# A change to a kernel

A Trainium2 kernel in Tile for eight cores. Each change is traced through the code before it is run; then its result is given, and at the end why.

## The inputs

From the reference program:

~~~python
kernel_name = 'mk_sandwich_d1_jaxref_r8_a65bbf'
~~~

The reference program's inputs, by name, type and shape, before any split over the cores:

~~~text
L0_attn_x: bfloat16 [4, 512, 256]
L0_attn_Wq: bfloat16 [256, 256]
L0_attn_Wk: bfloat16 [256, 256]
L0_attn_Wv: bfloat16 [256, 256]
L0_attn_Wo: bfloat16 [256, 256]
L0_ffn_gate_w: bfloat16 [16, 256]
L0_ffn_expert_gate_up: bfloat16 [16, 352, 256]
L0_ffn_expert_down: bfloat16 [16, 256, 176]
L0_ffn_shared_gate_up: bfloat16 [1408, 256]
L0_ffn_shared_down: bfloat16 [256, 704]
L0_ffn_shared_gate_vec: bfloat16 [1, 256]
~~~

## The kernel

This version passes the check below.

~~~python
import numpy as np
from concourse import mybir
import concourse.bass as bass
F16 = mybir.dt.float16
BF = mybir.dt.bfloat16
F32 = mybir.dt.float32
I32 = mybir.dt.int32
ACT = mybir.ActivationFunctionType
ALU = mybir.AluOpType
EPS = 1e-5
G8 = [list(range(8))]
NT = 28
def input_shard_spec():
    return {
        "L0_attn_x": (("core_a", "core_b"), None, None),
        "L0_ffn_expert_gate_up": (("core_a", "core_b", "hbm"), None, None),
        "L0_ffn_expert_down": (("core_a", "core_b", "hbm"), None, None),
    }
def _constants():
    ident = np.eye(128, dtype=np.float32)
    perm = np.zeros((128, 256), np.float32)
    for hd in range(8):
        for d in range(16):
            perm[16 * hd + d, 32 * hd + d] = 1.0
            if d % 2 == 0:
                perm[16 * hd + d + 1, 32 * hd + 16 + d] = -1.0
            else:
                perm[16 * hd + d - 1, 32 * hd + 16 + d] = 1.0
    r = np.arange(128)
    fold = ((r[:, None] // 32 == r[None, :] // 32) & (r[:, None] % 16 == r[None, :] % 16)).astype(np.float32)
    p88 = np.zeros((128, 88), np.float32)
    for e in range(2):
        for gu in range(2):
            for t in range(22):
                p88[44 * e + 22 * gu + t, 44 * (t // 11) + 22 * e + 11 * gu + t % 11] = 1.0
    c1 = np.concatenate([perm, ident], 1)
    c2 = np.concatenate([fold, p88], 1)
    inv = 10000.0 ** (-np.arange(0, 16, 2, dtype=np.float32) / 16.0)
    ang = np.arange(512, dtype=np.float32)[:, None] * inv[None, :].astype(np.float32)
    cos, sin = np.cos(ang), np.sin(ang)
    tab = np.zeros((128, 512), np.float32)
    for p in range(128):
        d = p % 32
        tab[p] = cos[:, d // 2] if d < 16 else sin[:, (d - 16) // 2]
    by_half = []
    for h in range(2):
        m = (np.arange(128)[:, None] <= 2 * np.arange(64)[None, :] + h).astype(np.float32)
        by_half.append(np.concatenate([tab[:, h::2], m], 1))
    f = np.float16
    return c1.astype(f), c2.astype(f), tab.astype(f), np.stack(by_half).astype(f)
def kernel(tc, ins, outs):
    nc = tc.nc
    ET = mybir.EngineType
    with tc.manual_schedule(engines={ET.PE, ET.Activation, ET.DVE}):
        _body(tc, nc, ins, outs)
def _body(tc, nc, ins, outs):
    c1_np, c2_np, tab_np, hq_np = _constants()
    c1_d = nc.inline_tensor(c1_np, name="c1")
    c2_d = nc.inline_tensor(c2_np, name="c2")
    tab_d = nc.inline_tensor(tab_np, name="rope")
    hq_d = nc.inline_tensor(hq_np, name="rope_half")
    x_d = ins["L0_attn_x"]
    out_d = outs[0]
    with tc.sbuf_pool(name="sb", bufs=1) as sb, tc.sbuf_pool(name="wk", bufs=3) as wk, \
            tc.psum_pool(name="ps", bufs=1) as ps:
        def big(name):
            return ps.tile([128, 2, 512], F32, name=name, tag="big", bufs=3)
        def one(name, tag="one"):
            return ps.tile([128, 512], F32, name=name, tag=tag, bufs=1)
        nc.scalar.preload_act_table_set("natural_log_exp_and_others")
        xt = [sb.tile([128, 2, 256], BF, name="xt%d" % t) for t in range(2)]
        c1 = sb.tile([128, 384], F16, name="c1")
        c2 = sb.tile([128, 216], F16, name="c2")
        tab = sb.tile([128, 512], F16, name="tab")
        wn = {nm: sb.tile([128, 2, 256], BF, name="w" + nm) for nm in ("k", "q", "v", "o")}
        def load_x(t):
            nc.sync.dma_start(out=xt[t][:], in_=x_d[0, 256 * t:256 * t + 256, :].rearrange("(j p) d -> p j d", p=128))
        def load_w(nm, eng):
            eng.dma_start(out=wn[nm][:], in_=ins["L0_attn_W" + nm].rearrange("(b p) i -> p b i", p=128))
        load_x(0)
        nc.scalar.dma_start(out=c1[:], in_=c1_d[:, :])
        load_x(1)
        load_w("q", nc.scalar)
        load_w("k", nc.scalar)
        nc.scalar.dma_start(out=tab[:], in_=tab_d[:, :])
        load_w("v", nc.scalar)
        warm = sb.tile([128, 512], BF, name="warm")
        nc.vector.memset(warm[:], 0.0)
        pid = nc.sync.partition_id()
        h = nc.sync.snap(pid % 2)
        hq = sb.tile([128, 320], F16, name="hq")
        nc.sync.dma_start(out=hq[:], in_=hq_d[bass.ds(h, 1)].rearrange("o p c -> (o p) c"))
        dve_h = nc.vector.snap(nc.vector.partition_id() % 2)
        VA = [sb.tile([128, 2, 16, 17], F16, name="VA%d" % t) for t in range(2)]
        eps = sb.tile([128, 1], F32, name="eps")
        nc.gpsimd.memset(eps[:], EPS)
        nc.gpsimd.dma_start(out=c2[:], in_=c2_d[:, :])
        for t in range(2):
            nc.gpsimd.memset(VA[t][:, :, :, 16:17], 1.0)
        gnat = sb.tile([88, 8, 256], BF, name="gnat")
        snat = sb.tile([88, 2, 256], BF, name="snat")
        dnat = sb.tile([128, 2, 2, 176], BF, name="dnat")
        sdnat = sb.tile([128, 2, 96], BF, name="sdnat")
        xq = sb.tile([128, 2, 256], BF, name="xq")
        gw = sb.tile([17, 256], BF, name="gw")
        nc.sync.dma_start(out=snat[:], in_=ins["L0_ffn_shared_gate_up"].rearrange("(g c q) h -> c q g h", g=2, c=8)[bass.ds(pid, 1)].rearrange("o q g h -> (o q) g h"))
        nc.sync.dma_start(out=sdnat[:, :, 0:88], in_=ins["L0_ffn_shared_down"].rearrange("(hh p) (c q) -> c p hh q", p=128, c=8)[bass.ds(pid, 1)].rearrange("o p hh q -> (o p) hh q"))
        nc.gpsimd.memset(sdnat[:, :, 88:96], 0.0)
        load_w("o", nc.sync)
        nc.sync.dma_start(out=gnat[:], in_=ins["L0_ffn_expert_gate_up"].rearrange("e (q j) h -> (e q) j h", j=8))
        for e in range(2):
            nc.gpsimd.dma_start(out=dnat[:, :, e, :], in_=ins["L0_ffn_expert_down"][e].rearrange("(hh p) i -> p hh i", p=128))
        nc.gpsimd.dma_start(out=gw[0:16, :], in_=ins["L0_ffn_gate_w"][:, :])
        nc.gpsimd.dma_start(out=gw[16:17, :], in_=ins["L0_ffn_shared_gate_vec"][:, :])
        nc.sync.dma_start(out=xq[:], in_=x_d[0].rearrange("(t p g) d -> g p t d", g=2, p=128)[bass.ds(h, 1)].rearrange("o p t d -> (o p) t d"))
        GS = sb.tile([128, 16, 4, 6], BF, name="GS")
        GA = [sb.tile([128, 16, 4, 11], BF, name="GA%d" % i) for i in range(2)]
        D = [sb.tile([128, 256], BF, name="D%d" % i) for i in range(4)]
        nc.gpsimd.memset(GS[:, 8:16, :, 5], 0.0)
        dre = sb.tile([128, 2, 22, 2, 8], BF, name="dre")
        perm = c1[:, 0:256]
        ident = c1[:, 256:384]
        fold = c2[:, 0:128]
        p88 = c2[0:88, 128:216]
        mask = hq[:, 256:320]
        def rsqrt_act(var, n, name):
            lv = wk.tile([128, n], F32, name="lv_" + name)
            nc.scalar.activation(out=lv[:], in_=var, func=ACT.Ln, bias=eps[:, 0:1])
            y = wk.tile([128, n], F32, name="rs_" + name)
            nc.scalar.activation(out=y[:], in_=lv[:], func=ACT.Exp, scale=-0.5)
            return y
        def rsqrt_dve(var, name):
            v = wk.tile([128, 1], F32, name="v_" + name)
            nc.vector.tensor_scalar(out=v[:], in0=var, scalar1=EPS, scalar2=256.0, op0=ALU.add, op1=ALU.mult)
            y = wk.tile([128, 1], F32, name="y_" + name)
            nc.vector.tensor_scalar(out=y[:].bitcast(I32), in0=v[:].bitcast(I32), scalar1=-0.5, scalar2=1597463007.0, op0=ALU.mult, op1=ALU.add)
            for c in (3.0, 12.0):
                a = wk.tile([128, 1], F32, name="a_" + name)
                nc.vector.scalar_tensor_tensor(out=a[:], in0=y[:], scalar=v[:, 0:1], in1=y[:], op0=ALU.mult, op1=ALU.mult)
                y2 = wk.tile([128, 1], F32, name="y2_" + name)
                nc.vector.scalar_tensor_tensor(out=y2[:], in0=a[:], scalar=c, in1=y[:], op0=ALU.subtract, op1=ALU.mult)
                y = y2
            return y
        def stats(src, mv, name):
            bs = wk.tile([128, 6], F32, name="bs_" + name)
            nc.vector.bn_stats(out=bs[:], in_=src)
            nc.vector.bn_aggr(out=mv, in_=bs[:])
        xn = [sb.tile([128, 2, 256], F16, name="xn%d" % t) for t in range(2)]
        xnT = [sb.tile([128, 2, 256], F16, name="xnT%d" % t) for t in range(2)]
        wT = {nm: sb.tile([128, 2, 512], BF, name="wT" + nm) for nm in ("k", "q")}
        wvT = sb.tile([128, 2, 256], BF, name="wvT")
        KT = [sb.tile([128, 4, 256], F16, name="KT%d" % t) for t in range(2)]
        QT = [sb.tile([128, 4, 128], F16, name="QT%d" % t) for t in range(2)]
        mv1 = [sb.tile([128, 2, 2], F32, name="mv1_%d" % t) for t in range(2)]
        rs1 = {}
        def ln1_stats(t):
            bss = []
            for j in range(2):
                bs = wk.tile([128, 6], F32, name="bs_x", tag="bs_x", bufs=4)
                nc.vector.bn_stats(out=bs[:], in_=xt[t][:, j, :])
                bss.append(bs)
            for j, bs in enumerate(bss):
                nc.vector.bn_aggr(out=mv1[t][:, j, :], in_=bs[:])
            rs1[t] = rsqrt_act(mv1[t][:, :, 1], 2, "x%d" % t)
        def ln1_apply(t):
            for j in range(2):
                nc.vector.tensor_scalar(out=xn[t][:, j, :], in0=xt[t][:, j, :], scalar1=mv1[t][:, j, 0:1], scalar2=rs1[t][:, j:j + 1],
                                        op0=ALU.subtract, op1=ALU.mult)
        def x_transpose(t):
            xp = one("xp")
            xpv = xp[:].bitcast(F16)[:, 0:512].rearrange("p (a b) -> p a b", a=2)
            for jj in range(2):
                for hh in range(2):
                    nc.tensor.transpose(xpv[:, hh, 128 * jj:128 * jj + 128], xn[t][:, jj, 128 * hh:128 * hh + 128], ident)
            nc.vector.tensor_copy(xnT[t][:], xpv)
        def w_prep(nm):
            wp = big("wp")
            for ih in range(2):
                for b in range(2):
                    nc.tensor.matmul(wp[:, ih, 256 * b:256 * b + 256], lhsT=wn[nm][:, b, 128 * ih:128 * ih + 128], rhs=perm, start=True, stop=True)
            nc.scalar.copy(wT[nm][:, 0, :], wp[:, 0, :])
            if nm == "q":
                nc.vector.tensor_copy(wT[nm][:, 1, :], wp[:, 1, :])
            else:
                nc.scalar.copy(wT[nm][:, 1, :], wp[:, 1, :])
        def wv_prep():
            wvp = one("wvp", "two")
            wvv = wvp[:].bitcast(F16)
            for b in range(2):
                for ih in range(2):
                    nc.tensor.transpose(wvv[:, 256 * ih + 128 * b:256 * ih + 128 * b + 128], wn["v"][:, b, 128 * ih:128 * ih + 128].bitcast(F16), ident)
            nc.scalar.copy(wvT[:], wvp[:].bitcast(BF)[:, 0:512].rearrange("p (a b) -> p a b", a=2))
        def q_proj(t):
            qp = big("qp")
            for g in range(4):
                for ih in range(2):
                    nc.tensor.matmul(qp[:, g // 2, 256 * (g % 2):256 * (g % 2) + 256], lhsT=wT["q"][:, ih, 128 * g:128 * g + 128],
                                     rhs=xnT[t][:, ih, :], start=(ih == 0), stop=(ih == 1))
            QA = wk.tile([128, 4, 128], F16, name="QA")
            src = qp[:].rearrange("p b (a c g) -> p g (b a) c", a=2, g=2)[:, bass.ds(dve_h, 1)].rearrange("p o a c -> p (o a) c")
            nc.vector.tensor_tensor(out=QA[:], in0=src, in1=hq[:, 128 * t:128 * t + 128].unsqueeze(1).to_broadcast([128, 4, 128]), op=ALU.mult)
            return QA
        def q_fold(t, QA):
            qs = one("qs", "two")
            nc.tensor.matmul(qs[:], lhsT=fold, rhs=QA[:].rearrange("p a b -> p (a b)"), start=True, stop=True)
            nc.scalar.mul(QT[t][:].rearrange("p a b -> p (a b)"), qs[:], 0.25)
        def k_proj(t):
            kp = big("kp")
            for g in range(4):
                for ih in range(2):
                    nc.tensor.matmul(kp[:, g // 2, 256 * (g % 2):256 * (g % 2) + 256], lhsT=wT["k"][:, ih, 128 * g:128 * g + 128],
                                     rhs=xnT[t][:, ih, :], start=(ih == 0), stop=(ih == 1))
            for g in (1, 3):
                nc.vector.tensor_tensor(out=KT[t][:, g - 1:g + 1, :], in0=kp[:, g // 2, :].rearrange("p (a c) -> p a c", a=2),
                                        in1=tab[:, 256 * t:256 * t + 256].unsqueeze(1).to_broadcast([128, 2, 256]), op=ALU.mult)
        def v_proj(t):
            vp = big("vp")[:, 0, :]
            for j in range(2):
                for ih in range(2):
                    nc.tensor.matmul(vp[:, 256 * j:256 * j + 256], lhsT=xnT[t][:, ih, 128 * j:128 * j + 128], rhs=wvT[:, ih, :], start=(ih == 0), stop=(ih == 1))
            nc.scalar.copy(VA[t][:, :, :, 0:16], vp.rearrange("p (j h d) -> p j h d", j=2, d=16))
        def prep_shared():
            sp_ = big("sp_")
            sv, sbv = sp_[:].bitcast(F16), sp_[:].bitcast(BF)
            for hh in range(2):
                for gu in range(2):
                    nc.tensor.transpose(sv[:, 0, 256 * hh + 88 * gu:256 * hh + 88 * gu + 88], snat[:, gu, 128 * hh:128 * hh + 128].bitcast(F16), ident[0:88, 0:88])
                nc.tensor.transpose(sv[0:96, 1, 128 * hh:128 * hh + 128], sdnat[:, hh, :].bitcast(F16), ident)
            yield "P"
            for hh in range(2):
                ssrc = sbv[:, 0, 256 * hh:256 * hh + 176].rearrange("p (g q) -> p g q", g=2)
                nc.vector.tensor_copy(GS[:, :, 2 * hh:2 * hh + 2, 0:5], ssrc[:, :, 0:80].rearrange("p g (m q) -> p q g m", m=5))
                nc.vector.tensor_copy(GS[:, 0:8, 2 * hh:2 * hh + 2, 5], ssrc[:, :, 80:88].rearrange("p g q -> p q g"))
                yield "D"
            nc.vector.tensor_copy(D[3][0:96, :], sbv[0:96, 1, 0:256])
            yield "D"
        def prep_gate_up():
            gps = []
            for hh in range(2):
                gp = one("gp", "two") if hh == 0 else big("gp")[:, 0, :]
                gv = (gp[:] if hh == 0 else gp).bitcast(F16)
                for j in range(8):
                    nc.tensor.transpose(gv[:, 88 * j:88 * j + 88], gnat[:, j, 128 * hh:128 * hh + 128].bitcast(F16), p88)
                gps.append((gp[:] if hh == 0 else gp).bitcast(BF))
                yield "P"
            for grp in range(2):
                for hh in range(2):
                    src = gps[hh][:, 0:704].rearrange("p (j r e c) -> p r e j c", j=8, r=2, e=2)
                    dst = GA[grp][:, :, 2 * hh:2 * hh + 2, :].rearrange("p (e j) g t -> p e j (g t)", e=2)
                    nc.vector.tensor_copy(dst, src[:, grp])
                    yield "D"
        def prep_down():
            for hh in range(2):
                nc.gpsimd.tensor_copy(dre[:, hh], dnat[:, hh].rearrange("p e (t j) -> p t e j", j=8))
            dp = one("dp", "two")
            dv, db = dp[:].bitcast(F16), dp[:].bitcast(BF)
            for gr in range(3):
                n = (128, 128, 96)[gr]
                for hh in range(2):
                    src = dre[:, hh].rearrange("p t e j -> p (t e j)")[:, 128 * gr:128 * gr + n].bitcast(F16)
                    nc.tensor.transpose(dv[0:n, 256 * gr + 128 * hh:256 * gr + 128 * hh + 128], src, ident)
            yield "P"
            for gr in range(3):
                n = (128, 128, 96)[gr]
                nc.vector.tensor_copy(D[gr][0:n, :], db[0:n, 256 * gr:256 * gr + 256])
                yield "D"
        GSall = sb.tile([128, 8 * 16, 4, 6], BF, name="GSall")
        GAall = [sb.tile([128, 8 * 16, 4, 11], BF, name="GAall%d" % i) for i in range(2)]
        DS = sb.tile([128, 6, 256], BF, name="DS")
        DA = sb.tile([128, 8, 256], BF, name="DA")
        DB = sb.tile([128, 8, 256], BF, name="DB")
        DC = sb.tile([128, 6, 256], BF, name="DC")
        def send_weights():
            gpat = "R p c -> S p R c"
            dpat = "R (t p) f -> S (R p) t f"
            def gop(dst, src):
                return (dst[:].rearrange("p (r q) a t -> p r (q a t)", r=8), src[:].rearrange("p q a t -> p (q a t)"), gpat, dst)
            sends = [gop(GSall, GS), (DS[:], D[3][0:96, :], dpat, DS), gop(GAall[0], GA[0]), (DA[:], D[0][:], dpat, DA),
                     gop(GAall[1], GA[1]), (DB[:], D[1][:], dpat, DB), (DC[:], D[2][0:96, :], dpat, DC)]
            with tc.collective(replica_groups=G8, shared_outs=[s[3][:] for s in sends], sems=7) as cc:
                incs = [cc.remote_dma_broadcast_einops(d, s, remote_sem=cc.sems[i], repeat=pat, sizes={"p": 16} if pat is dpat else None) for i, (d, s, pat, _) in enumerate(sends)]
                for i, s in enumerate(sends):
                    cc.wait_inc(cc.sems[i], incs[i], acquire=[s[3][:]])
        def w_gu(t, k, hh):
            if t >= 22:
                return GSall[:, :, 2 * hh + k, t - 22]
            return GAall[t // 11][:, :, 2 * hh + k, t % 11]
        def w_d(t):
            if t >= 22:
                return DS[:, t - 22, :]
            return (DA, DB, DC)[t // 8][:, t % 8, :]
        WoT = sb.tile([128, 2, 256], BF, name="WoT")
        gwT = sb.tile([128, 2, 17], BF, name="gwT")
        def wo_prep():
            op_ = one("op_", "two")
            ov = op_[:].bitcast(F16)
            for b in range(2):
                for hh in range(2):
                    nc.tensor.transpose(ov[:, 256 * hh + 128 * b:256 * hh + 128 * b + 128], wn["o"][:, b, 128 * hh:128 * hh + 128].bitcast(F16), ident)
            for hh in range(2):
                nc.tensor.transpose(ov[:, 512 + 32 * hh:512 + 32 * hh + 17], gw[:, 128 * hh:128 * hh + 128].bitcast(F16), ident[0:17, 0:17])
            ob_ = op_[:].bitcast(BF)
            nc.scalar.copy(WoT[:], ob_[:, 0:512].rearrange("p (a b) -> p a b", a=2))
            nc.scalar.copy(gwT[:], ob_[:, 512:576].rearrange("p (a b) -> p a b", a=2)[:, :, 0:17])
        NB = {0: (128, 64), 1: (128, 128, 128, 64)}
        W = {0: 192, 1: 448}
        def att_scores(t, g):
            res = []
            for pr in range(2):
                sx = big("sx")
                for kb in range(len(NB[t])):
                    n = NB[t][kb]
                    for i in range(2):
                        rows = slice(64 * pr + 32 * i, 64 * pr + 32 * i + 32)
                        nc.tensor.matmul(sx[:, i, 128 * kb:128 * kb + n], lhsT=KT[kb // 2][rows, g, 128 * (kb % 2):128 * (kb % 2) + 128], rhs=QT[t][rows, g, 128 - n:128],
                                         start=True, stop=True, tile_position=(64 * pr + 32 * i, 0))
                px = wk.tile([128, 2, W[t]], BF, name="px%d" % t, tag="px%d" % t, bufs=8)
                nc.scalar.activation(out=px[:], in_=sx[:, :, 0:W[t]], func=ACT.Exp)
                res.append(px)
            return res
        def att_mask(t, pxs):
            for px in pxs:
                vx = px[:, :, W[t] - 192:W[t]].rearrange("p i (a c) -> p i a c", c=64)[:, :, 0:3:2, :]
                nc.vector.tensor_tensor(out=vx, in0=vx, in1=mask.unsqueeze(1).unsqueeze(1).to_broadcast([128, 2, 2, 64]), op=ALU.mult)
        def att_pv(t, g, pxs, po):
            nb = len(NB[t])
            for j in range(4):
                hd = 4 * g + j
                px, i = pxs[j // 2], j % 2
                for kb in range(nb):
                    n = NB[t][kb]
                    nc.tensor.matmul(po[128 - n:128, hd, 0:17], lhsT=px[:, i, 128 * kb:128 * kb + n], rhs=VA[kb // 2][:, kb % 2, hd, :],
                                     start=(kb == 0), stop=(kb == nb - 1), skip_group_check=True, tile_position=(0, 128 - n))
        x1 = [sb.tile([128, 256], F32, name="x1_%d" % t) for t in range(2)]
        x1c = [sb.tile([128, 256], F32, name="x1c_%d" % t) for t in range(2)]
        xn2T = [sb.tile([128, 2, 128], F16, name="xn2T%d" % t) for t in range(2)]
        cwsg = [sb.tile([128, 2, 128], BF, name="cwsg%d" % t) for t in range(2)]
        def rsqrt_steps(var, name, out):
            v = wk.tile([128, 1], F32, name="v_" + name)
            nc.vector.tensor_scalar(out=v[:], in0=var, scalar1=EPS, scalar2=256.0, op0=ALU.add, op1=ALU.mult)
            yield "D"
            y = wk.tile([128, 1], F32, name="y_" + name)
            nc.vector.tensor_scalar(out=y[:].bitcast(I32), in0=v[:].bitcast(I32), scalar1=-0.5, scalar2=1597463007.0, op0=ALU.mult, op1=ALU.add)
            yield "D"
            for c in (3.0, 12.0):
                a = wk.tile([128, 1], F32, name="a_" + name)
                nc.vector.scalar_tensor_tensor(out=a[:], in0=y[:], scalar=v[:, 0:1], in1=y[:], op0=ALU.mult, op1=ALU.mult)
                yield "D"
                y2 = wk.tile([128, 1], F32, name="y2_" + name)
                nc.vector.scalar_tensor_tensor(out=y2[:], in0=a[:], scalar=c, in1=y[:], op0=ALU.subtract, op1=ALU.mult)
                yield "D"
                y = y2
            out.append(y)
        def ln_steps(src, name, out):
            bs = wk.tile([128, 6], F32, name="bs_" + name)
            nc.vector.bn_stats(out=bs[:], in_=src)
            yield "D"
            mv = wk.tile([128, 2], F32, name="mv_" + name)
            nc.vector.bn_aggr(out=mv[:], in_=bs[:])
            yield "D"
            out.append(mv)
            yield from rsqrt_steps(mv[:, 1:2], name, out)
        def mid(t, po, use_exp=False):
            nm = "m%d" % t
            rc = wk.tile([128, 16], F32, name="rc")
            nc.vector.reciprocal(out=rc[:], in_=po[:, :, 16])
            yield "D"
            an = wk.tile([128, 256], F16, name="an")
            nc.vector.tensor_tensor(out=an[:].rearrange("p (h d) -> p h d", d=16), in0=po[:, :, 0:16], in1=rc[:].unsqueeze(2).to_broadcast([128, 16, 16]), op=ALU.mult)
            yield "D"
            tp = one("tp", "two")
            tv = tp[:].bitcast(F16)
            for kk in range(2):
                nc.tensor.transpose(tv[:, 128 * kk:128 * kk + 128], an[:, 128 * kk:128 * kk + 128], ident)
            yield "P"
            aT = wk.tile([128, 256], F16, name="aT")
            nc.vector.tensor_copy(aT[:], tv[:, 0:256])
            yield "D"
            wo = one("wo", "two")
            for kk in range(2):
                nc.tensor.matmul(wo[:, 0:256], lhsT=aT[:, 128 * kk:128 * kk + 128], rhs=WoT[:, kk, :], start=(kk == 0), stop=(kk == 1))
            yield "P"
            o1, o2 = [], []
            yield from ln_steps(wo[:, 0:256], "a" + nm, o1)
            mv, rs = o1
            nc.vector.scalar_tensor_tensor(out=x1[t][:], in0=wo[:, 0:256], scalar=rs[:, 0:1], in1=xq[:, t, :], op0=ALU.mult, op1=ALU.add)
            yield "D"
            yield from ln_steps(x1[t][:], "b" + nm, o2)
            mv2, rs2 = o2
            xn2 = wk.tile([128, 256], F16, name="xn2")
            nc.vector.tensor_scalar(out=xn2[:], in0=x1[t][:], scalar1=mv2[:, 0:1], scalar2=rs2[:, 0:1], op0=ALU.subtract, op1=ALU.mult)
            yield "D"
            tp = one("tp2", "two")
            tv = tp[:].bitcast(F16)
            for kk in range(2):
                nc.tensor.transpose(tv[:, 128 * kk:128 * kk + 128], xn2[:, 128 * kk:128 * kk + 128], ident)
            yield "P"
            nc.vector.tensor_copy(xn2T[t][:], tv[:, 0:256].rearrange("p (a b) -> p a b", a=2))
            yield "X"
            lg = one("lg", "two")
            for kk in range(2):
                nc.tensor.matmul(lg[:, 0:17], lhsT=xn2T[t][:, kk, :], rhs=gwT[:, kk, :], start=(kk == 0), stop=(kk == 1))
            yield "P"
            l = wk.tile([128, 17], F32, name="l")
            nc.vector.tensor_copy(l[:], lg[:, 0:17])
            yield "D"
            m8 = wk.tile([128, 8], F32, name="m8")
            nc.vector.max(out=m8[:], in_=l[:, 0:16])
            ls = wk.tile([128, 17], F32, name="ls")
            nc.vector.tensor_scalar(out=ls[:, 16:17], in0=l[:, 16:17], scalar1=-1.0, scalar2=None, op0=ALU.mult)
            yield "D"
            nc.vector.tensor_scalar(out=ls[:, 0:16], in0=l[:, 0:16], scalar1=m8[:, 0:1], scalar2=None, op0=ALU.subtract)
            e = wk.tile([128, 17], F32, name="e")
            if use_exp:
                nc.scalar.activation(out=e[:], in_=ls[:], func=ACT.Exp)
            else:
                nc.scalar.activation(out=e[:], in_=ls[:], func=ACT.Tanh, scale=0.5)
            m4 = wk.tile([128, 8], F32, name="m4")
            nc.vector.tensor_copy(m4[:, 0:4], m8[:, 0:4])
            nc.vector.memset(m4[:, 4:8], 3.0e38)
            yield "D"
            rl = wk.tile([128, 16], F32, name="rl")
            nc.vector.match_replace(out=rl[:], in_to_replace=m4[:], in_values=l[:, 0:16], imm_value=-3.0e38)
            yield "D"
            sel = wk.tile([128, 16], F32, name="sel")
            nc.vector.tensor_tensor(out=sel[:], in0=rl[:], in1=l[:, 0:16], op=ALU.not_equal)
            yield "D"
            cwx = wk.tile([128, 2, 128], F16, name="cwx")
            sg = wk.tile([128, 1], F32, name="sg")
            if use_exp:
                s1 = wk.tile([128, 1], F32, name="s1")
                nc.vector.tensor_scalar(out=s1[:], in0=e[:, 16:17], scalar1=1.0, scalar2=None, op0=ALU.add)
                yield "D"
                nc.vector.reciprocal(out=sg[:], in_=s1[:])
                ex = e
            else:
                dn = wk.tile([128, 16], F32, name="dn")
                nc.vector.tensor_scalar(out=dn[:], in0=e[:, 0:16], scalar1=-1.0, scalar2=1.0, op0=ALU.mult, op1=ALU.add)
                nc.vector.tensor_scalar(out=sg[:], in0=e[:, 16:17], scalar1=-0.5, scalar2=0.5, op0=ALU.mult, op1=ALU.add)
                yield "D"
                nc.vector.reciprocal(out=dn[:], in_=dn[:])
                yield "D"
                ex = wk.tile([128, 16], F32, name="ex")
                nc.vector.scalar_tensor_tensor(out=ex[:], in0=e[:, 0:16], scalar=1.0, in1=dn[:], op0=ALU.add, op1=ALU.mult)
            yield "D"
            nc.vector.tensor_copy(cwx[:, 1, :], sg[:].to_broadcast([128, 128]))
            w = wk.tile([128, 16], F32, name="w")
            sm = wk.tile([128, 1], F32, name="sm")
            nc.vector.scalar_tensor_tensor(out=w[:], in0=sel[:], scalar=1.0, in1=ex[:, 0:16], op0=ALU.mult, op1=ALU.mult, accum_out=sm[:])
            yield "D"
            rr = wk.tile([128, 1], F32, name="rr")
            nc.vector.reciprocal(out=rr[:], in_=sm[:])
            yield "D"
            nc.vector.tensor_scalar(out=cwx[:, 0, :].rearrange("p (e j) -> p e j", j=8), in0=w[:].unsqueeze(2).to_broadcast([128, 16, 8]), scalar1=rr[:, 0:1], scalar2=None, op0=ALU.mult)
            yield "D"
            cp = one("cp", "two")
            cv = cp[:].bitcast(F16)
            for a in (1, 0):
                nc.tensor.transpose(cv[:, 128 * a:128 * a + 128], cwx[:, a, :], ident)
            yield "P"
            nc.vector.tensor_copy(cwsg[t][:], cv[:, 0:256].rearrange("p (a b) -> p a b", a=2))
            yield "D"
            mr = wk.tile([128, 1], F32, name="mr")
            nc.vector.tensor_tensor(out=mr[:], in0=mv[:, 0:1], in1=rs[:], op=ALU.mult)
            nc.vector.tensor_scalar(out=x1c[t][:], in0=x1[t][:], scalar1=mr[:, 0:1], scalar2=None, op0=ALU.subtract)
            yield "D"
        def adv(gen, n):
            for _ in range(n):
                if next(gen, None) is None:
                    return
        def until(gen, label):
            for got in gen:
                if got == label:
                    return
        quads = [(22, 23, 24, 25), (26, 27, 0, 1)] + [tuple(range(2 + 4 * i, 6 + 4 * i)) for i in range(5)]
        def moe_up(t, qi):
            gu = big("gu")
            for k in range(2):
                for ti, tile in enumerate(quads[qi]):
                    for hh in range(2):
                        nc.tensor.matmul(gu[:, k, 128 * ti:128 * ti + 128], lhsT=w_gu(tile, k, hh), rhs=xn2T[t][:, hh, :], start=(hh == 0), stop=(hh == 1))
            return gu
        def moe_scale(t, qi, ht, h2):
            for (a, b, which) in (((0, 4, 1),), ((0, 2, 1), (2, 4, 0)))[qi] if qi < 2 else ((0, 4, 0),):
                eng = nc.vector if t == 0 and qi < 3 else nc.gpsimd
                eng.tensor_tensor(out=h2[:, a:b, :], in0=ht[:, a:b, :], in1=cwsg[t][:, which, :].unsqueeze(1).to_broadcast([128, b - a, 128]), op=ALU.mult)
        def moe_down(t, qi, h2, y):
            for ti, tile in enumerate(quads[qi]):
                nc.tensor.matmul(y[:, 0:256], lhsT=h2[:, ti, :], rhs=w_d(tile), start=(qi == 0 and ti == 0), stop=(qi == 6 and ti == 3))
        every = [sb.tile([128, 8, 256], BF, name="every%d" % t) for t in range(2)]
        def final(t, y):
            if t == 0:
                o = []
                yield from ln_steps(y[:, 0:256], "f0", o)
                mv, rs = o
            else:
                mv = wk.tile([128, 2], F32, name="mvf")
                stats(y[:, 0:256], mv[:], "f")
                rs = rsqrt_act(mv[:, 1:2], 1, "f")
            t0 = wk.tile([128, 256], F32, name="t0")
            nc.vector.tensor_scalar(out=t0[:], in0=y[:, 0:256], scalar1=mv[:, 0:1], scalar2=rs[:, 0:1], op0=ALU.subtract, op1=ALU.mult)
            yield "D"
            ob = wk.tile([128, 256], BF, name="ob", tag="ob", bufs=2)
            nc.vector.tensor_tensor(out=ob[:], in0=t0[:], in1=x1c[t][:], op=ALU.add)
            with tc.collective(replica_groups=G8, shared_outs=[every[t][:]], sems=1) as cc:
                inc = cc.remote_dma_broadcast_einops(every[t][:], ob[:], remote_sem=cc.sems[0], repeat="R p f -> S p R f")
                cc.wait_inc(cc.sems[0], inc, acquire=[every[t][:]])
            nc.sync.dma_start(out=out_d[:, :, :].rearrange("b (t p h) d -> t p b (h d)", t=2, h=2)[t],
                              in_=every[t][:].rearrange("p (b h) d -> p b (h d)", h=2))
            yield "D"
        wps = big("wps")
        for i in range(8):
            nc.tensor.matmul(wps[:, 0, :], lhsT=warm[:, 0:128], rhs=warm[:], start=True, stop=True)
        ln1_stats(0)
        ln1_stats(1)
        ln1_apply(0)
        w_prep("q")
        x_transpose(0)
        ln1_apply(1)
        w_prep("k")
        x_transpose(1)
        wv_prep()
        pS = prep_shared()
        adv(pS, 1)
        QA = q_proj(0)
        adv(pS, 3)
        k_proj(0)
        q_fold(0, QA)
        poA = one("poA")
        poA_ = poA[:].rearrange("p (h d) -> p h d", d=32)
        pA = [att_scores(0, 0)]
        v_proj(0)
        att_mask(0, pA[0])
        pA.append(att_scores(0, 1))
        QA = q_proj(1)
        att_pv(0, 0, pA[0], poA_)
        att_mask(0, pA[1])
        pA.append(att_scores(0, 2))
        k_proj(1)
        att_pv(0, 1, pA[1], poA_)
        att_mask(0, pA[2])
        q_fold(1, QA)
        pA.append(att_scores(0, 3))
        att_pv(0, 2, pA[2], poA_)
        v_proj(1)
        pB = [att_scores(1, 0)]
        att_mask(0, pA[3])
        wo_prep()
        att_pv(0, 3, pA[3], poA_)
        pG = prep_gate_up()
        adv(pG, 2)
        mA = mid(0, poA_)
        adv(mA, 2)
        adv(pG, 2)
        pB.append(att_scores(1, 1))
        adv(mA, 1)
        att_mask(1, pB[0])
        adv(pG, 2)
        adv(mA, 1)
        poB = one("poB")
        poB_ = poB[:].rearrange("p (h d) -> p h d", d=32)
        adv(mA, 1)
        att_pv(1, 0, pB[0], poB_)
        pB.append(att_scores(1, 2))
        adv(mA, 6)
        att_mask(1, pB[1])
        adv(mA, 3)
        att_pv(1, 1, pB[1], poB_)
        pB.append(att_scores(1, 3))
        pD = prep_down()
        adv(mA, 4)
        adv(pD, 1)
        adv(mA, 2)
        att_mask(1, pB[2])
        adv(pD, 3)
        send_weights()
        until(mA, "X")
        att_pv(1, 2, pB[2], poB_)
        gus = {0: moe_up(0, 0)}
        att_mask(1, pB[3])
        att_pv(1, 3, pB[3], poB_)
        adv(mA, 2)
        mB = mid(1, poB_)
        adv(mB, 2)
        gus[1] = moe_up(0, 1)
        adv(mA, 100)
        ys, h2s, hts = {}, {}, {}
        plan = {1: (1, 0, 1), 2: (1, 0, 3), 3: (0, 2, 3), 4: (0, 2, 3), 5: (0, 2, 3), 6: (1, 1, 0), 7: (1, 1, 2), 8: (0, 4, 4), 9: (1, 2, 0)}
        fplan = {10: (0, 1, 2), 11: (0, 2, 3), 12: (0, 2, 9)}
        gen = mB
        LAG = 3
        for k in range(14 + LAG):
            t, qi = k // 7, k % 7
            if k == 10:
                adv(mB, 100)
                gen = final(0, ys[0])
            p = plan.get(k, fplan.get(k, (0, 0, 0)))
            if k < 14:
                if k not in gus:
                    gus[k] = moe_up(t, qi)
                adv(gen, p[0])
                hs = wk.tile([128, 512], BF, name="hs", tag="hs", bufs=4)
                nc.scalar.activation(out=hs[:], in_=gus[k][:, 0, :], func=ACT.Silu)
                adv(gen, p[1])
                ht = wk.tile([128, 4, 128], BF, name="ht", tag="ht", bufs=5)
                nc.vector.tensor_tensor(out=ht[:].rearrange("p a b -> p (a b)"), in0=gus[k][:, 1, :], in1=hs[:], op=ALU.mult)
                adv(gen, p[2])
                hts[k] = ht
            for kk in {7: (), 8: (), 9: (7, 8, 9)}.get(k, (k,) if k < 14 else ()):
                h2s[kk] = wk.tile([128, 4, 128], BF, name="h2", tag="h2", bufs=6)
                moe_scale(kk // 7, kk % 7, hts[kk], h2s[kk])
            if k >= LAG:
                kk = k - LAG
                if kk % 7 == 0:
                    ys[kk // 7] = one("y%d" % (kk // 7), "one" if kk == 0 else "two")
                moe_down(kk // 7, kk % 7, h2s[kk], ys[kk // 7])
            if k == 13:
                nc.scalar.preload_act_table_set("natural_log_exp_and_others")
        adv(final(1, ys[1]), 100)
~~~

## The check

Each version is built for the chip and then run in the instruction-level simulator with its race detector on. The run must end, and the outputs must be finite and agree with the reference within bounds. A version can fail by a data race, a semaphore race, a deadlock, NaN or inf, wrong values, a read of memory that it has not written, or a refusal by the build. The simulator fills memory that was never written with NaN and refuses most reads of bytes that still belong to an earlier tile. Tile gives a tile its slot at its first write; tiles of one tag take their slots in the order in which the code first writes them, while other ready work may be reordered; a deadlock over slots is found when the kernel is built.

## Change 1, to the kernel above

~~~diff
--- before.py
+++ after.py
@@ -147,9 +147,9 @@
             nc.vector.bn_aggr(out=mv, in_=bs[:])
         xn = [sb.tile([128, 2, 256], F16, name="xn%d" % t) for t in range(2)]
         xnT = [sb.tile([128, 2, 256], F16, name="xnT%d" % t) for t in range(2)]
-        wT = {nm: sb.tile([128, 2, 512], BF, name="wT" + nm) for nm in ("k", "q")}
+        wT = {nm: [sb.tile([128, 512], BF, name="wT%s%d" % (nm, i)) for i in range(2)] for nm in ("k", "q")}
         wvT = sb.tile([128, 2, 256], BF, name="wvT")
-        KT = [sb.tile([128, 4, 256], F16, name="KT%d" % t) for t in range(2)]
+        KT = [[sb.tile([128, 2, 256], F16, name="KT%d%d" % (t, g)) for g in range(2)] for t in range(2)]
         QT = [sb.tile([128, 4, 128], F16, name="QT%d" % t) for t in range(2)]
         mv1 = [sb.tile([128, 2, 2], F32, name="mv1_%d" % t) for t in range(2)]
         rs1 = {}
@@ -178,11 +178,11 @@
             for ih in range(2):
                 for b in range(2):
                     nc.tensor.matmul(wp[:, ih, 256 * b:256 * b + 256], lhsT=wn[nm][:, b, 128 * ih:128 * ih + 128], rhs=perm, start=True, stop=True)
-            nc.scalar.copy(wT[nm][:, 0, :], wp[:, 0, :])
+            nc.scalar.copy(wT[nm][0][:], wp[:, 0, :])
             if nm == "q":
-                nc.vector.tensor_copy(wT[nm][:, 1, :], wp[:, 1, :])
+                nc.vector.tensor_copy(wT[nm][1][:], wp[:, 1, :])
             else:
-                nc.scalar.copy(wT[nm][:, 1, :], wp[:, 1, :])
+                nc.scalar.copy(wT[nm][1][:], wp[:, 1, :])
         def wv_prep():
             wvp = one("wvp", "two")
             wvv = wvp[:].bitcast(F16)
@@ -190,29 +190,35 @@
                 for ih in range(2):
                     nc.tensor.transpose(wvv[:, 256 * ih + 128 * b:256 * ih + 128 * b + 128], wn["v"][:, b, 128 * ih:128 * ih + 128].bitcast(F16), ident)
             nc.scalar.copy(wvT[:], wvp[:].bitcast(BF)[:, 0:512].rearrange("p (a b) -> p a b", a=2))
-        def q_proj(t):
-            qp = big("qp")
+        def proj(nm, t, out):
+            p = big(nm + "p")
             for g in range(4):
                 for ih in range(2):
-                    nc.tensor.matmul(qp[:, g // 2, 256 * (g % 2):256 * (g % 2) + 256], lhsT=wT["q"][:, ih, 128 * g:128 * g + 128],
+                    nc.tensor.matmul(p[:, g // 2, 256 * (g % 2):256 * (g % 2) + 256], lhsT=wT[nm][ih][:, 128 * g:128 * g + 128],
                                      rhs=xnT[t][:, ih, :], start=(ih == 0), stop=(ih == 1))
+                if g == 1:
+                    yield "P"
+            out.append(p)
+            yield "P"
+        def q_proj(t, out):
+            ps_ = []
+            yield from proj("q", t, ps_)
             QA = wk.tile([128, 4, 128], F16, name="QA")
-            src = qp[:].rearrange("p b (a c g) -> p g (b a) c", a=2, g=2)[:, bass.ds(dve_h, 1)].rearrange("p o a c -> p (o a) c")
+            src = ps_[0][:].rearrange("p b (a c g) -> p g (b a) c", a=2, g=2)[:, bass.ds(dve_h, 1)].rearrange("p o a c -> p (o a) c")
             nc.vector.tensor_tensor(out=QA[:], in0=src, in1=hq[:, 128 * t:128 * t + 128].unsqueeze(1).to_broadcast([128, 4, 128]), op=ALU.mult)
-            return QA
+            out.append(QA)
+            yield "D"
         def q_fold(t, QA):
             qs = one("qs", "two")
             nc.tensor.matmul(qs[:], lhsT=fold, rhs=QA[:].rearrange("p a b -> p (a b)"), start=True, stop=True)
             nc.scalar.mul(QT[t][:].rearrange("p a b -> p (a b)"), qs[:], 0.25)
         def k_proj(t):
-            kp = big("kp")
-            for g in range(4):
-                for ih in range(2):
-                    nc.tensor.matmul(kp[:, g // 2, 256 * (g % 2):256 * (g % 2) + 256], lhsT=wT["k"][:, ih, 128 * g:128 * g + 128],
-                                     rhs=xnT[t][:, ih, :], start=(ih == 0), stop=(ih == 1))
-            for g in (1, 3):
-                nc.vector.tensor_tensor(out=KT[t][:, g - 1:g + 1, :], in0=kp[:, g // 2, :].rearrange("p (a c) -> p a c", a=2),
+            ps_ = []
+            yield from proj("k", t, ps_)
+            for g in range(2):
+                nc.vector.tensor_tensor(out=KT[t][g][:], in0=ps_[0][:, g, :].rearrange("p (a c) -> p a c", a=2),
                                         in1=tab[:, 256 * t:256 * t + 256].unsqueeze(1).to_broadcast([128, 2, 256]), op=ALU.mult)
+                yield "D"
         def v_proj(t):
             vp = big("vp")[:, 0, :]
             for j in range(2):
@@ -235,25 +241,23 @@
             nc.vector.tensor_copy(D[3][0:96, :], sbv[0:96, 1, 0:256])
             yield "D"
         def prep_gate_up():
-            gps = []
+            gp = big("gp")
+            gv, gb = gp[:].bitcast(F16), gp[:].bitcast(BF)
             for hh in range(2):
-                gp = one("gp", "two") if hh == 0 else big("gp")[:, 0, :]
-                gv = (gp[:] if hh == 0 else gp).bitcast(F16)
                 for j in range(8):
-                    nc.tensor.transpose(gv[:, 88 * j:88 * j + 88], gnat[:, j, 128 * hh:128 * hh + 128].bitcast(F16), p88)
-                gps.append((gp[:] if hh == 0 else gp).bitcast(BF))
+                    nc.tensor.transpose(gv[:, hh, 88 * j:88 * j + 88], gnat[:, j, 128 * hh:128 * hh + 128].bitcast(F16), p88)
                 yield "P"
             for grp in range(2):
                 for hh in range(2):
-                    src = gps[hh][:, 0:704].rearrange("p (j r e c) -> p r e j c", j=8, r=2, e=2)
+                    src = gb[:, hh, 0:704].rearrange("p (j r e c) -> p r e j c", j=8, r=2, e=2)
                     dst = GA[grp][:, :, 2 * hh:2 * hh + 2, :].rearrange("p (e j) g t -> p e j (g t)", e=2)
                     nc.vector.tensor_copy(dst, src[:, grp])
                     yield "D"
         def prep_down():
             for hh in range(2):
                 nc.gpsimd.tensor_copy(dre[:, hh], dnat[:, hh].rearrange("p e (t j) -> p t e j", j=8))
-            dp = one("dp", "two")
-            dv, db = dp[:].bitcast(F16), dp[:].bitcast(BF)
+            dp = big("dp")[:, 0, :]
+            dv, db = dp.bitcast(F16), dp.bitcast(BF)
             for gr in range(3):
                 n = (128, 128, 96)[gr]
                 for hh in range(2):
@@ -304,20 +308,17 @@
             nc.scalar.copy(gwT[:], ob_[:, 512:576].rearrange("p (a b) -> p a b", a=2)[:, :, 0:17])
         NB = {0: (128, 64), 1: (128, 128, 128, 64)}
         W = {0: 192, 1: 448}
-        def att_scores(t, g):
-            res = []
-            for pr in range(2):
-                sx = big("sx")
-                for kb in range(len(NB[t])):
-                    n = NB[t][kb]
-                    for i in range(2):
-                        rows = slice(64 * pr + 32 * i, 64 * pr + 32 * i + 32)
-                        nc.tensor.matmul(sx[:, i, 128 * kb:128 * kb + n], lhsT=KT[kb // 2][rows, g, 128 * (kb % 2):128 * (kb % 2) + 128], rhs=QT[t][rows, g, 128 - n:128],
-                                         start=True, stop=True, tile_position=(64 * pr + 32 * i, 0))
-                px = wk.tile([128, 2, W[t]], BF, name="px%d" % t, tag="px%d" % t, bufs=8)
-                nc.scalar.activation(out=px[:], in_=sx[:, :, 0:W[t]], func=ACT.Exp)
-                res.append(px)
-            return res
+        def att_pair(t, g, pr):
+            sx = big("sx")
+            for kb in range(len(NB[t])):
+                n = NB[t][kb]
+                for i in range(2):
+                    rows = slice(64 * pr + 32 * i, 64 * pr + 32 * i + 32)
+                    nc.tensor.matmul(sx[:, i, 128 * kb:128 * kb + n], lhsT=KT[kb // 2][g // 2][rows, g % 2, 128 * (kb % 2):128 * (kb % 2) + 128], rhs=QT[t][rows, g, 128 - n:128],
+                                     start=True, stop=True, tile_position=(64 * pr + 32 * i, 0))
+            px = wk.tile([128, 2, W[t]], BF, name="px%d" % t, tag="px%d" % t, bufs=8)
+            nc.scalar.activation(out=px[:], in_=sx[:, :, 0:W[t]], func=ACT.Exp)
+            return px
         def att_mask(t, pxs):
             for px in pxs:
                 vx = px[:, :, W[t] - 192:W[t]].rearrange("p i (a c) -> p i a c", c=64)[:, :, 0:3:2, :]
@@ -516,85 +517,118 @@
         ln1_apply(0)
         w_prep("q")
         x_transpose(0)
+        w_prep("k")
         ln1_apply(1)
-        w_prep("k")
+        Q = [[], []]
+        gq = q_proj(0, Q[0])
+        adv(gq, 3)
+        wv_prep()
         x_transpose(1)
-        wv_prep()
+        gk = k_proj(0)
+        adv(gk, 2)
+        q_fold(0, Q[0][0])
+        adv(gk, 2)
+        v_proj(0)
         pS = prep_shared()
-        adv(pS, 1)
-        QA = q_proj(0)
-        adv(pS, 3)
-        k_proj(0)
-        q_fold(0, QA)
+        wo_prep()
+        P = {}
+        def S(t, i):
+            P[t, i] = att_pair(t, i // 2, i % 2)
+        def M(t, i):
+            att_mask(t, [P[t, i]])
         poA = one("poA")
         poA_ = poA[:].rearrange("p (h d) -> p h d", d=32)
-        pA = [att_scores(0, 0)]
-        v_proj(0)
-        att_mask(0, pA[0])
-        pA.append(att_scores(0, 1))
-        QA = q_proj(1)
-        att_pv(0, 0, pA[0], poA_)
-        att_mask(0, pA[1])
-        pA.append(att_scores(0, 2))
-        k_proj(1)
-        att_pv(0, 1, pA[1], poA_)
-        att_mask(0, pA[2])
-        q_fold(1, QA)
-        pA.append(att_scores(0, 3))
-        att_pv(0, 2, pA[2], poA_)
+        def PV(t, g, po):
+            att_pv(t, g, [P[t, 2 * g], P[t, 2 * g + 1]], po)
+        S(0, 0); S(0, 1)
+        adv(pS, 4)
+        S(0, 2); M(0, 0); M(0, 1)
+        gq = q_proj(1, Q[1])
+        adv(gq, 1)
+        S(0, 3)
+        PV(0, 0, poA_)
+        adv(gq, 2)
+        M(0, 2); M(0, 3)
+        S(0, 4)
+        gk = k_proj(1)
+        adv(gk, 1)
+        S(0, 5)
+        PV(0, 1, poA_)
+        M(0, 4); M(0, 5)
+        S(0, 6)
+        adv(gk, 2)
+        q_fold(1, Q[1][0])
+        S(0, 7)
+        PV(0, 2, poA_)
+        M(0, 6); M(0, 7)
+        adv(gk, 1)
+        S(1, 0)
+        PV(0, 3, poA_)
+        mA = mid(0, poA_)
+        adv(mA, 2)
+        S(1, 1)
+        adv(mA, 1)
         v_proj(1)
-        pB = [att_scores(1, 0)]
-        att_mask(0, pA[3])
-        wo_prep()
-        att_pv(0, 3, pA[3], poA_)
+        adv(mA, 2)
         pG = prep_gate_up()
-        adv(pG, 2)
-        mA = mid(0, poA_)
-        adv(mA, 2)
-        adv(pG, 2)
-        pB.append(att_scores(1, 1))
+        adv(pG, 1)
+        S(1, 2)
+        M(1, 0)
         adv(mA, 1)
-        att_mask(1, pB[0])
+        M(1, 1)
+        adv(mA, 2)
+        adv(pG, 1)
+        adv(mA, 2)
+        S(1, 3)
+        poB = one("poB")
+        poB_ = poB[:].rearrange("p (h d) -> p h d", d=32)
+        PV(1, 0, poB_)
+        adv(mA, 2)
+        M(1, 2)
         adv(pG, 2)
         adv(mA, 1)
-        poB = one("poB")
-        poB_ = poB[:].rearrange("p (h d) -> p h d", d=32)
-        adv(mA, 1)
-        att_pv(1, 0, pB[0], poB_)
-        pB.append(att_scores(1, 2))
-        adv(mA, 6)
-        att_mask(1, pB[1])
-        adv(mA, 3)
-        att_pv(1, 1, pB[1], poB_)
-        pB.append(att_scores(1, 3))
+        S(1, 4)
+        M(1, 3)
+        adv(mA, 2)
+        adv(pG, 2)
+        adv(mA, 2)
+        PV(1, 1, poB_)
+        S(1, 5)
+        M(1, 4)
+        adv(mA, 2)
         pD = prep_down()
-        adv(mA, 4)
         adv(pD, 1)
         adv(mA, 2)
-        att_mask(1, pB[2])
-        adv(pD, 3)
+        S(1, 6)
+        adv(pD, 1)
+        M(1, 5)
+        adv(mA, 2)
+        PV(1, 2, poB_)
+        S(1, 7)
+        nc.scalar.preload_act_table_set("silu_and_others")
+        adv(pD, 2)
         send_weights()
         until(mA, "X")
-        att_pv(1, 2, pB[2], poB_)
+        M(1, 6); M(1, 7)
         gus = {0: moe_up(0, 0)}
-        att_mask(1, pB[3])
-        att_pv(1, 3, pB[3], poB_)
-        adv(mA, 2)
+        PV(1, 3, poB_)
         mB = mid(1, poB_)
-        adv(mB, 2)
-        gus[1] = moe_up(0, 1)
-        adv(mA, 100)
         ys, h2s, hts = {}, {}, {}
-        plan = {1: (1, 0, 1), 2: (1, 0, 3), 3: (0, 2, 3), 4: (0, 2, 3), 5: (0, 2, 3), 6: (1, 1, 0), 7: (1, 1, 2), 8: (0, 4, 4), 9: (1, 2, 0)}
-        fplan = {10: (0, 1, 2), 11: (0, 2, 3), 12: (0, 2, 9)}
-        gen = mB
+        plan = {0: (0, 1, 1, 2), 1: (0, 0, 4, 4), 2: (0, 1, 2, 0), 3: (1, 1, 0, 2), 4: (1, 1, 4, 4), 5: (1, 0, 4, 4), 6: (1, 1, 1, 0),
+                7: (1, 1, 1, 2), 8: (1, 0, 4, 4), 9: (1, 1, 2, 0), 10: (2, 0, 2, 2), 11: (2, 0, 2, 3), 12: (2, 0, 2, 9)}
+        late = {0: (), 1: (), 2: (0, 1, 2), 7: (), 8: (), 9: (7, 8, 9)}
+        gens = {0: mA, 1: mB}
         LAG = 3
         for k in range(14 + LAG):
             t, qi = k // 7, k % 7
+            if k == 3:
+                adv(mA, 100)
+                adv(mB, 2)
             if k == 10:
                 adv(mB, 100)
-                gen = final(0, ys[0])
-            p = plan.get(k, fplan.get(k, (0, 0, 0)))
+                gens[2] = final(0, ys[0])
+            p = plan.get(k, (0, 0, 0, 0))
+            gen, p = gens[p[0]], p[1:]
             if k < 14:
                 if k not in gus:
                     gus[k] = moe_up(t, qi)
@@ -606,7 +640,7 @@
                 nc.vector.tensor_tensor(out=ht[:].rearrange("p a b -> p (a b)"), in0=gus[k][:, 1, :], in1=hs[:], op=ALU.mult)
                 adv(gen, p[2])
                 hts[k] = ht
-            for kk in {7: (), 8: (), 9: (7, 8, 9)}.get(k, (k,) if k < 14 else ()):
+            for kk in late.get(k, (k,) if k < 14 else ()):
                 h2s[kk] = wk.tile([128, 4, 128], BF, name="h2", tag="h2", bufs=6)
                 moe_scale(kk // 7, kk % 7, hts[kk], h2s[kk])
             if k >= LAG:
~~~

### Trace

1. The diff, hunk by hunk.
 - `wT[nm]` becomes two [128,512] BF tiles, and `KT[t]` becomes two [128,2,256] F16 tiles.
 - `w_prep` copies into `wT[nm][0]` and `wT[nm][1]`.
 - `proj` replaces the matmul loops of `q_proj` and `k_proj`, which become generators. The PSUM tag is `big`.
 - `prep_gate_up` uses one `big` tile with a bank per `hh`. `prep_down` moves from tag `two` to `big`.
 - `att_scores` becomes `att_pair`, one `sx` per call, indexing `KT[kb // 2][g // 2][rows, g % 2, ...]`.
 - The main order is rewritten: `S`, `M`, `PV`, counts of `adv`, a preload of `silu_and_others`, and new `plan`, `late`, `gens`.
 - The loop over `late` decides when `moe_scale` runs.

2. Do the split tiles keep their bytes? `wT` is written as [0] and [1] and read as `wT[nm][ih][:, 128 * g:128 * g + 128]`, with g up to 3 ending at column 512. `KT[t][g]` receives `ps_[0][:, g, :]`, which is head groups 2g and 2g+1, and is read as `[g // 2][rows, g % 2]`. The mapping agrees. The DVE operands are the same kinds as before.

3. Do the projection generators reach their writes? `proj` yields twice, then `q_proj` yields once more, and `k_proj` twice more. `adv(gq, 3)` reaches `out.append(QA)` before `q_fold(0, Q[0][0])`. For t=1, advances of 1 and 2 give 3, again before `q_fold(1, Q[1][0])`. For `gk` of t=1, advances of 1, 2 and 1 give 4, so both halves of `KT[1]` are written before `S(1, 0)`. These closures are by count.

4. Can the three `big` slots lock up? The risky point is `S(0, 7)`: `kp` of t=1 is still held, because its second DVE read comes at the later `adv(gk, 1)`, behind `M(0, 7)`, which itself depends on `S(0, 7)`. If the slot had to be that of `kp`, this would be a cycle. Slots come from a free pool, and `S(0, 5)` has been read by its Exp, so its slot is available. `gp` is likewise held across `S(1, 2)` to `S(1, 4)`, with two other slots circulating. No cycle is shown.

5. Are `two` and `one` released in order? `two` passes through wvp, qs, op_, qs, then the tiles of `mA`. `gp` and `dp` have left this tag. `mB` starts only after `adv(mA, 100)` at k=3. `one` passes from poA to poB after steps 1 and 2 of `mA`, and from poB to `y0` after `adv(mB, 2)` at k=3, ahead of `moe_down` in that trip. These orders close.

6. Are the weights complete before `send_weights()`? `pS` gets 4 steps of 4; `pG` gets 1+1+2+2=6 of 6; `pD` gets 1+1+2=4 of 4. So GS, GA and D are all written. The columns fit: `dv` ends at 768 of 1024 half-words, and `gv` at 704.

7. The steps of `mid` are numbered by yield. rc 1, an 2, tp 3, aT 4, wo 5. `ln_steps` gives bs 6, mv 7, v 8, y 9, and two rounds of a and y2, 10 to 13. x1 is 14. The second `ln_steps` takes 15 to 22. xn2 is 23. The transposes into tp2 are 24. `nc.vector.tensor_copy(xn2T[t][:], ...)` runs in step 25, ending at `yield "X"`. Afterwards: lg 26, l 27, m8 28, Tanh 29, rl 30, sel 31, dn 32, reciprocal 33, ex 34, w 35, rr 36, cwx 37, cp 38, `cwsg` 39, x1c 40.

8. Is `mA` at the right place? Its advances before `until` are 2+1+2+1+2+2+2+1+2+2+2+2+2=23. `until(mA, "X")` then takes steps 24 and 25, so `xn2T[0]` is written before `moe_up(0, 0)`. Plans 0, 1 and 2 add 4, 8 and 3, giving 40. `late[2]` runs `moe_scale` for 0, 1 and 2 after that, so `cwsg[0]` exists.

9. Is `mB` at the right place? `mB = mid(1, poB_)` is made and not advanced until k=3. At k=3: `adv(mB, 2)` gives 2. The plan entry's first number picks the generator, so entry 3, `(1, 1, 0, 2)`, adds 3, total 5. Entry 4, `(1, 1, 4, 4)`, adds 9, total 14. Entry 5, `(1, 0, 4, 4)`, adds 8, total 22. Entry 6, `(1, 1, 1, 0)`, adds 2, total 24.

10. What does k=7 do with 24 steps done? `t, qi = 1, 0`; `gus` holds 0 to 6, so `gus[k] = moe_up(t, qi)` runs at once, ahead of `adv(gen, p[0])`. Its matmuls take `rhs=xn2T[t][:, hh, :]` with t=1. The only writer of `xn2T[1]` is step 25 of `mB`. That step is reached by the `adv(gen, 1)` of this same trip, one statement after the read has been emitted.

11. Does the count hold against the old code? There `adv(mB, 2)` and entries 1 to 6 gave 2+2+4+5+5+5+2=25, which is exactly the `X` step before k=7. So the numbering of step 7 fits, and the new plan is one short.

12. Can dependency tracking repair this? Dependencies follow the order of tracing, so the later copy becomes a write after the read. `xn2T1` is in `sb` with its own name, so no earlier tile content stands in for it. PE keeps its order under `manual_schedule`. The read meets bytes that nothing has written, and the tile has not even had a first write to give it a slot.

13. The remaining places. At k=9, entries 7, 8 and 9 add 4, 8 and 3 for a total of 39, so `cwsg[1]` is written just before `late[9]`. `gens[2]` is set at k=10 after `moe_down` of quad 6 ran at k=9. `ht` holds at most 3 unscaled tiles of 5, and h2 about 4 of 6.

14. The weighing: the slot question in step 4 is only a possibility and closes on the free pool. The read of `xn2T[1]` by `moe_up(1, 0)` at k=7 is certain on every schedule. The forecast is a refused read of memory that was never written. NaN in the output would be the later effect of the same fault.

Verdict before the run: it reads memory that it has not written, or goes out of bounds (chance of passing: 4 in 100).

### Result

The version read memory that it had not written, or went out of bounds.

~~~text
concourse.bass_interp.WorkerFailure: Worker process crashed during simulation: 1 (exit code 1), 2 (exit code 1), 3 (exit code 1), 4 (exit code 1), 5 (exit code 1), 6 (exit code 1), 7 (exit code 1), 8 (exit code 1)
Worker 1 raised RuntimeError: Attempt to read data for sbuf tensor xn2T1_193 (id: 65) accessed memory that's uninitialized
(The other workers' errors are in this exception's `raised`, and on stderr.)
~~~

## Trying a fix

Step 10 found this fault: the message's `xn2T1_193` is `xn2T[1]`, read by `moe_up(1, 0)` at k=7 with `mB` at 24 of 25 steps. Entry 6 of `plan` must supply the missing `X` step; a last count of 1 does so after that trip's `ht`.

~~~diff
--- before.py
+++ after.py
@@ -615,5 +615,5 @@
         mB = mid(1, poB_)
         ys, h2s, hts = {}, {}, {}
-        plan = {0: (0, 1, 1, 2), 1: (0, 0, 4, 4), 2: (0, 1, 2, 0), 3: (1, 1, 0, 2), 4: (1, 1, 4, 4), 5: (1, 0, 4, 4), 6: (1, 1, 1, 0),
+        plan = {0: (0, 1, 1, 2), 1: (0, 0, 4, 4), 2: (0, 1, 2, 0), 3: (1, 1, 0, 2), 4: (1, 1, 4, 4), 5: (1, 0, 4, 4), 6: (1, 1, 1, 1),
                 7: (1, 1, 1, 2), 8: (1, 0, 4, 4), 9: (1, 1, 2, 0), 10: (2, 0, 2, 2), 11: (2, 0, 2, 3), 12: (2, 0, 2, 9)}
         late = {0: (), 1: (), 2: (0, 1, 2), 7: (), 8: (), 9: (7, 8, 9)}
~~~

Before k=7 `mB` now gets 2+3+9+8+3=25 steps, so the copy into `xn2T[1]` is emitted before `moe_up(1, 0)`. Entries 7, 8 and 9 then give 4+8+3, ending at 40, and `cwsg[1]` still precedes `late[9]`. The `two` tiles keep their order, and no tile is added. What remains is a second fault in the reordered tail that the early stop hid; none shows in the counts. Chance of passing: 88 in 100.

The patched version passed the check.

The run confirms that the patch cures the fault and shows no second one; it was simulated only, not run on a chip. The patch gives up no part of the change. It moves step 25 of `mB` from trip 7 to trip 6, and, as the later counts stay, steps 29, 37 and 40 each come one trip earlier too. "Entry 6 of `plan` must supply the missing `X` step" is too strong: `adv(mB, 3)` at `k == 3` would by count supply it too, untested.

## Why change 1 failed

The deciding rule comes from Tile: dependencies follow the traced order, so a copy traced after the matmuls is a write after their read and cannot feed them. The first kernel was protected by its total of 25 steps before trip 7.

A chip would be harmed too (not run): the tracked order makes the copy wait for the matmuls, so they would multiply whatever bytes the tile held.

The trace in hindsight. Steps 9 and 10 decided it, and they hold on a recount. Steps 6, 8 and 11 hold too.

Step 12's "PE keeps its order under `manual_schedule`" is not needed for the verdict, since the tracked order alone puts the read first. Step 4's doubt about the `big` slots is settled as far as the check goes: the failing version was built, and the patched version keeps those lines and passed.

To carry over. When a change retimes generators by hand-counted `adv` calls, number the yields up to each shared buffer's write and sum the advances before its first read, counting the reading trip's own advances only if they stand before the read.
